# Field-embedding gather, three-layer compressed interaction products, and a dense top network

A Trainium2 kernel in raw Bass, and a series of changes to it. Each change is traced through the code, then its result is given.

The 1024 rows are handled in `NT` = 8 tiles of 128; for each tile Pool gathers 32 field embeddings, splits them into three BF16 parts, and PE transposes them and spreads them through the two banks of `stage`. ACT moves those units to SBUF, except the `rot` units, which DVE reads in place; DVE and Pool form the products in `z` and `z_pool`, and PE contracts them with the layer weights into `acc` over six phases (three layers, two sides). In the first two layers ACT applies the relu into `xk` in PSUM and copies it to `xk_copy` for Pool, which cannot read PSUM, and in the third it applies the relu into `x3` in SBUF, while DVE sums over the embedding dimension. The units that prepare the next tile and the dense layers of the previous tile are interleaved with the current tile's steps, and SP issues the other loads and writes each result row from `y_sb`. The engines are ordered by counting semaphores, and in the loops most thresholds are computed from the tile index `i`.

## The inputs

The reference program's inputs, by name, type and shape:

~~~text
dense_ctx: float32 [1024, 16]
ids: int32 [1024, 32]
tbl_0: float32 [1000, 16]
tbl_1: float32 [1250, 16]
tbl_2: float32 [1000, 16]
tbl_3: float32 [125000, 16]
tbl_4: float32 [1250, 16]
tbl_5: float32 [125000, 16]
tbl_6: float32 [1000, 16]
tbl_7: float32 [1250, 16]
tbl_8: float32 [1250, 16]
tbl_9: float32 [125000, 16]
tbl_10: float32 [12500, 16]
tbl_11: float32 [12500, 16]
tbl_12: float32 [125000, 16]
tbl_13: float32 [1250, 16]
tbl_14: float32 [125000, 16]
tbl_15: float32 [125000, 16]
tbl_16: float32 [12500, 16]
tbl_17: float32 [1250, 16]
tbl_18: float32 [1000, 16]
tbl_19: float32 [12500, 16]
tbl_20: float32 [12500, 16]
tbl_21: float32 [1250, 16]
tbl_22: float32 [1000, 16]
tbl_23: float32 [1250, 16]
tbl_24: float32 [1000, 16]
tbl_25: float32 [1250, 16]
tbl_26: float32 [1000, 16]
tbl_27: float32 [1250, 16]
tbl_28: float32 [12500, 16]
tbl_29: float32 [1250, 16]
tbl_30: float32 [1000, 16]
tbl_31: float32 [1250, 16]
W_top1: float32 [208, 512]
b_top1: float32 [512]
W_top2: float32 [512, 256]
b_top2: float32 [256]
W_top3: float32 [256, 1]
L0_rec_W0: float32 [32, 32, 64]
L0_rec_W1: float32 [32, 64, 64]
L0_rec_W2: float32 [32, 64, 64]
~~~

## The kernel

This version passes the check below.

~~~python
from contextlib import ExitStack
import numpy as np
import concourse.bass as bass
from concourse import mybir
F32 = mybir.dt.float32
BF16 = mybir.dt.bfloat16
I32 = mybir.dt.int32
ALU = mybir.AluOpType
ACT = mybir.ActivationFunctionType
AX_X = mybir.AxisListType.X
B, M, D = 1024, 32, 16
H = 64
P = 128
NT = B // P
SIDES, BLOCKS, ROWS = 2, 2, 32
COLS = D * ROWS
WIDE = BLOCKS * COLS
TILES = M * H // P
TILES0 = 16 * M // P
F1, F2 = 512, 256
NCTX = 16
PARTS = 3
ZIN = 3 * H
K3 = H + NCTX
A, Bs = 0, 1
POOL_TILES = (4, 9, 14)
SLOTS, POOL_SLOTS = 3, 2
EARLY = 20
PHASES = [(0, A), (0, Bs), (1, A), (1, Bs), (2, A), (2, Bs)]
STEPS = {0: TILES0, 1: TILES, 2: TILES}
def phase_start(layer, side):
    return sum(STEPS[l] for l, s in PHASES[: PHASES.index((layer, side))])
STEPS_PER_TILE = sum(STEPS[l] for l, _ in PHASES)
DVE_Z_PER_TILE = SIDES * TILES0 * BLOCKS + 4 * (TILES - len(POOL_TILES))
POOL_Z_PER_TILE = 4 * len(POOL_TILES)
def make_units(first, last):
    at = {}
    def put(layer, side, step, units):
        at.setdefault((layer, side, step), []).extend(units)
    for t in range(1, TILES0):
        for s in (A, Bs):
            put(0, s, t - 1, [("rot", s, t, c) for c in range(BLOCKS)])
    put(0, A, TILES0 - 1, [("rot", Bs, 0, c) for c in range(BLOCKS)])
    x0b = [("x0", Bs, t, c) for t in range(TILES) for c in range(BLOCKS)]
    if not first:
        put(1, A, 3, [("h1", 0), ("h1", 1)])
        put(1, A, 7, [("h2",)])
        put(1, A, 11, [("y",)])
    for n, u in enumerate(x0b):
        put(1, A, 2 + n * 14 // len(x0b), [u])
    if not last:
        put(1, Bs, 3, [("T", 0)])
        put(1, Bs, 4, [("T", 1)])
        for n in range(4):
            put(1, Bs, 7 + n, [("rep", n // 2, n % 2)])
        x0a = [("x0", A, t, c) for t in range(TILES) for c in range(BLOCKS)]
        for n, u in enumerate(x0a[:13]):
            put(2, A, 3 + n, [u])
        for n, u in enumerate(x0a[13:]):
            put(2, Bs, 2 + n * 11 // 19, [u])
        put(2, Bs, 13, [("rot", A, 0, c) for c in range(BLOCKS)])
    return at
def events(first, last):
    at = make_units(first, last)
    out = []
    for layer, side in PHASES:
        for step in range(STEPS[layer]):
            out.append(("step", layer, side, step))
            out += [("unit", u) for u in at.get((layer, side, step), [])]
        out.append(("end", layer, side))
    return out
def units_of(first, last):
    return [e[1] for e in events(first, last) if e[0] == "unit"]
PROLOGUE = ([("T", 0), ("T", 1)] + [("rep", n // 2, n % 2) for n in range(4)]
            + [("x0", A, t, c) for t in range(TILES) for c in range(BLOCKS)] + [("rot", A, 0, c) for c in range(BLOCKS)])
EPILOGUE = [("h1", 0), ("h1", 1), ("h2",), ("y",)]
def act_reads(u):
    return u[0] != "rot"
def count_act(units):
    return sum(act_reads(u) for u in units)
UNITS_FIRST, UNITS_TILE, UNITS_LAST = (len(units_of(*x)) for x in ((True, False), (False, False), (False, True)))
ACT_FIRST, ACT_TILE, ACT_LAST = (count_act(units_of(*x)) for x in ((True, False), (False, False), (False, True)))
assert not (len(PROLOGUE) % 2 or UNITS_FIRST % 2 or UNITS_TILE % 2 or UNITS_LAST % 2)
def units_before(i, first):
    return len(PROLOGUE) if first else i * UNITS_TILE + (len(PROLOGUE) + UNITS_FIRST - UNITS_TILE)
def act_units_before(i, first):
    return count_act(PROLOGUE) if first else i * ACT_TILE + (count_act(PROLOGUE) + ACT_FIRST - ACT_TILE)
def dve_steps():
    return [(l, s, t) for l, s in PHASES for t in range(STEPS[l]) if l == 0 or t not in POOL_TILES]
def dve_z_after(layer, side, step, block=1):
    n = 0
    for l, s, t in dve_steps():
        if l == 0:
            if (l, s, t) == (layer, side, step):
                return n + block + 1
            n += BLOCKS
        else:
            n += 1
            if (l, s, t) == (layer, side, step):
                return n
def pool_steps():
    return [(l, s, t) for l, s in PHASES if l for t in POOL_TILES]
def reuse_wait(steps, n, slots, i):
    if n >= slots:
        l, s, t = steps[n - slots]
        return i * STEPS_PER_TILE + phase_start(l, s) + t + 1
    if isinstance(i, int) and i == 0:
        return None
    l, s, t = steps[n - slots]
    return i * STEPS_PER_TILE + (phase_start(l, s) + t + 1 - STEPS_PER_TILE)
def x0a_taken(i, first, t):
    if first:
        return count_act(PROLOGUE[:PROLOGUE.index(("x0", A, t, BLOCKS - 1)) + 1])
    units = units_of(False, False)
    n = count_act(units[:units.index(("x0", A, t, BLOCKS - 1)) + 1])
    return i * ACT_TILE + (act_units_before(0, False) - ACT_TILE + n)
def x0b_taken(i, first, t, units):
    n = count_act(units[:units.index(("x0", Bs, t, BLOCKS - 1)) + 1])
    return act_units_before(i, first) + n
def t1_before(i):
    n = units_of(False, False).index(("T", 1)) + 1
    return i * UNITS_TILE + (units_before(0, False) - UNITS_TILE + n)
RED_PER_TILE = 8
RED_X1 = {A: 1, Bs: 2}
RED_X2 = {A: 3, Bs: 6}
RED_X3A = 5
def build(nc, ids, ctx_t, tables, sel, ident, w0a, w0b, w0d, w1, w2, wt1, bt1, wt2, bt2, wt3, out):
    with ExitStack() as stack:
        def sb(name, shape, dt=F32):
            return stack.enter_context(nc.sbuf_tensor(name, shape, dt))
        def sem(name):
            return stack.enter_context(nc.semaphore(name))
        sel_sb = sb("sel_sb", [PARTS * M, TILES + 1 + TILES0, P], BF16)
        ident_sb = sb("ident_sb", [P, P], BF16)
        w0_sb = sb("w0_sb", [P, TILES0, H])
        w0d_sb = sb("w0d_sb", [2 * M, H])
        w1_sb = sb("w1_sb", [P, TILES, H])
        w2_sb = sb("w2_sb", [P, TILES, H])
        wt1_sb = sb("wt1_sb", [P, 2, F1])
        wt2_sb = sb("wt2_sb", [P, F1 // P, F2])
        wt3_sb = sb("wt3_sb", [P, F2 // P])
        bt1_sb = sb("bt1_sb", [P, F1 // P])
        bt2_sb = sb("bt2_sb", [P, F2 // P])
        ones = sb("ones", [P, 1])
        idx = sb("idx", [P, M], I32)
        emb = sb("emb", [P, M, D])
        parts = sb("parts", [P, D, PARTS, M], BF16)
        x0t = sb("x0t", [PARTS * M, SIDES * WIDE], BF16)
        x0rep = sb("x0rep", [P, SIDES, TILES, WIDE])
        x0four = sb("x0four", [P, SIDES, WIDE])
        squares = sb("squares", [SIDES * M, WIDE])
        xk_copy = sb("xk_copy", [P, SIDES, WIDE])
        z = sb("z", [P, SLOTS, WIDE])
        z_pool = sb("z_pool", [P, POOL_SLOTS, WIDE])
        x3 = sb("x3", [P, COLS])
        in12 = sb("in12", [P, P])
        in3 = sb("in3", [K3, P])
        h1 = sb("h1", [P, F1 // P, P])
        h2 = sb("h2", [P, F2 // P, P])
        y_sb = sb("y_sb", [1, P])
        w0b_sb = z[:, 0, 0:TILES0 * H].rearrange("p (t k) -> p t k", t=TILES0)
        xk = stack.enter_context(nc.psum_tensor("xk", [P, SIDES, WIDE], F32))
        acc = stack.enter_context(nc.psum_tensor("acc", [P, SIDES, COLS], F32))
        stage = stack.enter_context(nc.psum_tensor("stage", [P, 2, COLS], F32))
        const_in = sem("const_in")
        w0_in = sem("w0_in")
        w_in = sem("w_in")
        idx_in = sem("idx_in")
        ctx_in = sem("ctx_in")
        gathered = sem("gathered")
        ones_set = sem("ones_set")
        split = sem("split")
        w0_ready = sem("w0_ready")
        unit_ready = sem("unit_ready")
        unit_taken = sem("unit_taken")
        z_ready = sem("z_ready")
        z_pool_ready = sem("z_pool_ready")
        step_done = sem("step_done")
        xk_ready = sem("xk_ready")
        xk_copied = sem("xk_copied")
        x3_ready = sem("x3_ready")
        reduced = sem("reduced")
        y_out = sem("y_out")
        block = stack.enter_context(nc.Block())
        def over_tiles(eng, body, tail=1):
            body(0, True, False, False)
            with eng.Fori(1, NT - tail) as i:
                body(i, False, False, False)
            for i in range(NT - tail, NT):
                body(i, False, i == NT - 1, i == NT - 2)
        @block.sync
        def _(sp):
            sp.sem_inc(y_out, 16)
            sp.dma_start(idx[:], ids[0:P, :]).then_inc(idx_in, 16)
            sp.dma_start(sel_sb[:], sel).then_inc(const_in, 16)
            sp.dma_start(ident_sb[:], ident).then_inc(const_in, 16)
            sp.dma_start(w0_sb[:], w0a).then_inc(w0_in, 16)
            sp.dma_start(w0b_sb, w0b).then_inc(w0_in, 16)
            for s in range(SIDES):
                sp.dma_start(w0d_sb[s * M:(s + 1) * M, :], w0d).then_inc(w_in, 16)
            sp.dma_start(w1_sb[:], w1).then_inc(w_in, 16)
            sp.dma_start(w2_sb[:], w2).then_inc(w_in, 16)
            sp.dma_start(wt1_sb[:, 0, :], wt1[0:P, :]).then_inc(w_in, 16)
            sp.dma_start(wt1_sb[0:K3, 1, :], wt1[P:P + K3, :]).then_inc(w_in, 16)
            sp.dma_start(wt2_sb[:], wt2.rearrange("(t p) n -> p t n", p=P)).then_inc(w_in, 16)
            sp.dma_start(wt3_sb[:], wt3).then_inc(w_in, 16)
            sp.dma_start(bt1_sb[:], bt1).then_inc(w_in, 16)
            sp.dma_start(bt2_sb[:], bt2).then_inc(w_in, 16)
            sp.wait_ge(gathered, 16 * M)
            sp.dma_start(idx[:], ids[P:2 * P, :]).then_inc(idx_in, 16)
            def body(i, first, last, before_last):
                units = units_of(first, last)
                if not first:
                    sp.wait_ge(unit_ready, units_before(i, first) + (units.index(("h1", 1)) + 1))
                sp.dma_start(in3[H:K3, :], ctx_t[:, bass.ds(i * P, P)]).then_inc(ctx_in, 16)
                if not first:
                    sp.wait_ge(unit_taken, act_units_before(i, first)
                               + count_act(units[:units.index(("y",)) + 1]))
                    sp.dma_start(out[bass.ds(i - 1, 1), :], y_sb[:]).then_inc(y_out, 16)
                if not last and not before_last:
                    sp.wait_ge(gathered, i * (16 * M) + 32 * M)
                    sp.dma_start(idx[:], ids[bass.ds(i * P + 2 * P, P), :]).then_inc(idx_in, 16)
            over_tiles(sp, body, tail=2)
            sp.wait_ge(unit_taken, act_units_before(NT - 1, False) + ACT_LAST + len(EPILOGUE))
            sp.dma_start(out[NT - 1:NT, :], y_sb[:]).then_inc(y_out, 16)
            sp.wait_ge(y_out, 16 * NT + 16)
        @block.gpsimd
        def _(pool):
            def gathers(tables_now):
                for m in tables_now:
                    pool.indirect_dma_start(
                        out=emb[:, m, :], out_offset=None, in_=tables[m],
                        in_offset=bass.IndirectOffsetOnAxis(ap=idx[:, m:m + 1], axis=0),
                    ).then_inc(gathered, 16)
            def split_parts(j):
                one = ones[:, 0:1].unsqueeze(2).to_broadcast([P, M, D])
                part = [parts[:, :, n, :].rearrange("p d m -> p m d") for n in range(PARTS)]
                pool.wait_ge(gathered, j * (16 * M) + 16 * M)
                pool.tensor_mul(part[0], emb[:], one).then_inc(split, 1)
                pool.wait_ge(split, j * 4 + 1)
                pool.tensor_sub(emb[:], emb[:], part[0]).then_inc(split, 1)
                pool.wait_ge(split, j * 4 + 2)
                pool.tensor_mul(part[1], emb[:], one).then_inc(split, 1)
                pool.wait_ge(split, j * 4 + 3)
                pool.tensor_sub(part[2], emb[:], part[1]).then_inc(split, 1)
            pool.memset(ones[:], 1.0).then_inc(ones_set, 1)
            pool.wait_ge(ones_set, 1)
            pool.wait_ge(idx_in, 16)
            gathers(range(M))
            split_parts(0)
            pool.wait_ge(split, 4)
            pool.wait_ge(idx_in, 32)
            gathers(range(EARLY))
            def body(i, first, last, before_last):
                units = units_of(first, last)
                steps = pool_steps()
                def product(n):
                    layer, side, t = steps[n]
                    if layer == 1:
                        if side == A:
                            pool.wait_ge(unit_taken, x0a_taken(i, first, t))
                        else:
                            pool.wait_ge(unit_taken, x0b_taken(i, first, t, units))
                    pool.wait_ge(xk_copied, i * 4 + PHASES.index((layer, side)) - 1)
                    used = reuse_wait(steps, n, POOL_SLOTS, i)
                    if used is not None:
                        pool.wait_ge(step_done, used)
                    pool.tensor_mul(z_pool[:, n % POOL_SLOTS, :], x0rep[:, side, t, :],
                                    xk_copy[:, side, :]).then_inc(z_pool_ready, 1)
                if not last:
                    gathers(range(EARLY, EARLY + 8))
                product(0)
                if not last:
                    gathers(range(EARLY + 8, EARLY + 10))
                product(1)
                if not last:
                    gathers(range(EARLY + 10, M))
                product(2)
                if not last:
                    j = i + 1
                    if first:
                        pool.wait_ge(unit_ready, 2)
                    else:
                        pool.wait_ge(unit_ready, t1_before(i))
                    split_parts(j)
                    if not before_last:
                        pool.wait_ge(split, i * 4 + 8)
                        pool.wait_ge(idx_in, i * 16 + 48)
                done = 0
                for n in range(3, POOL_Z_PER_TILE):
                    product(n)
                    if not last and not before_last:
                        more = EARLY * (n - 2) // (POOL_Z_PER_TILE - 3)
                        gathers(range(done, more))
                        done = more
            over_tiles(pool, body, tail=2)
        @block.tensor
        def _(pe):
            def free_bank(i, units, n, first, prologue=False):
                if prologue:
                    if n >= 2:
                        pe.wait_ge(unit_taken, n - 1)
                    return
                if n < 2:
                    pe.wait_ge(z_ready, i * DVE_Z_PER_TILE + n + 1)
                    return
                u = units[n - 2]
                if act_reads(u):
                    pe.wait_ge(unit_taken, act_units_before(i, first) + count_act(units[:n - 1]))
                else:
                    _, side, t, c = u
                    pe.wait_ge(z_ready, i * DVE_Z_PER_TILE + dve_z_after(0, side, t, c))
            def make(u, n, waits=None):
                bank = stage[:, n % 2, :]
                if u[0] == "T":
                    bank = bank.bitcast(BF16)
                    for k in range(D // 2):
                        d = u[1] * (D // 2) + k
                        last = pe.transpose(bank[0:PARTS * M, k * P:(k + 1) * P],
                                            parts[:, d, :, :].rearrange("p a m -> p (a m)"), ident_sb[:])
                elif u[0] in ("rep", "x0", "rot"):
                    w = {"rep": TILES, "x0": u[2], "rot": TILES + 1 + u[2]}[u[0]]
                    side, c = u[1], u[-1]
                    at = (side * BLOCKS + c) * COLS
                    last = pe.matmul(bank, sel_sb[:, w, :], x0t[:, at:at + COLS], start=True, stop=True)
                elif u[0] == "h1":
                    for m in range(2 * u[1], 2 * u[1] + 2):
                        o = bank[:, (m % 2) * P:(m % 2 + 1) * P]
                        pe.matmul(o, wt1_sb[:, 0, m * P:(m + 1) * P], in12[:], start=True, stop=False)
                        last = pe.matmul(o, wt1_sb[0:K3, 1, m * P:(m + 1) * P], in3[:], start=False, stop=True)
                elif u[0] == "h2":
                    for m in range(F2 // P):
                        for k in range(F1 // P):
                            last = pe.matmul(bank[:, m * P:(m + 1) * P], wt2_sb[:, k, m * P:(m + 1) * P],
                                             h1[:, k, :], start=(k == 0), stop=(k == F1 // P - 1))
                else:
                    for k in range(F2 // P):
                        last = pe.matmul(bank[0:1, 0:P], wt3_sb[:, k:k + 1], h2[:, k, :],
                                         start=(k == 0), stop=(k == F2 // P - 1))
                last.then_inc(unit_ready, 1)
            def mlp_waits(u, i, taken_before):
                if u == ("h1", 0):
                    pe.wait_ge(reduced, i * RED_PER_TILE)
                    pe.wait_ge(ctx_in, i * 16)
                elif u[0] in ("h2", "y"):
                    pe.wait_ge(unit_taken, taken_before)
            pe.wait_ge(const_in, 32)
            for n, u in enumerate(PROLOGUE):
                if u == ("T", 0):
                    pe.wait_ge(split, 4)
                if n == 2:
                    pe.wait_ge(unit_taken, 2)
                free_bank(0, PROLOGUE, n, True, prologue=True)
                make(u, n)
            pe.wait_ge(w0_ready, 1)
            pe.wait_ge(w_in, 16 * 10)
            def body(i, first, last, before_last):
                units = units_of(first, last)
                n = 0
                pool_n = 0
                for e in events(first, last):
                    if e[0] == "unit":
                        u = e[1]
                        if u == ("T", 0):
                            pe.wait_ge(split, i * 4 + 8)
                        if u == ("rep", 0, 0):
                            pe.wait_ge(unit_taken, act_units_before(i, first)
                                       + count_act(units[:units.index(("T", 1)) + 1]))
                        before = {"h1": None, "h2": ("h1", 1), "y": ("h2",)}
                        if u[0] in before:
                            mlp_waits(u, i, act_units_before(i, first)
                                      + (count_act(units[:units.index(before[u[0]]) + 1]) if before[u[0]] else 0))
                        free_bank(i, units, n, first)
                        make(u, n)
                        n += 1
                        continue
                    if e[0] == "end":
                        continue
                    _, layer, side, t = e
                    w = {0: w0_sb, 1: w1_sb, 2: w2_sb}[layer]
                    if layer == 0 and t == 0:
                        if not first:
                            pe.wait_ge(x3_ready, i * 2 + (side - 1))
                        for c in range(BLOCKS):
                            pe.matmul(acc[c * H:(c + 1) * H, side, :], w0d_sb[side * M:(side + 1) * M, :],
                                      squares[side * M:(side + 1) * M, c * COLS:(c + 1) * COLS],
                                      start=True, stop=False)
                    if layer and t in POOL_TILES:
                        src = z_pool[:, pool_n % POOL_SLOTS, :]
                        pool_n += 1
                        pe.wait_ge(z_pool_ready, i * POOL_Z_PER_TILE + pool_n)
                    else:
                        src = z[:, dve_steps().index((layer, side, t)) % SLOTS, :]
                        pe.wait_ge(z_ready, i * DVE_Z_PER_TILE + dve_z_after(layer, side, t))
                    for c in range(BLOCKS):
                        mm = pe.matmul(acc[c * H:(c + 1) * H, side, :], w[:, t, :],
                                       src[:, c * COLS:(c + 1) * COLS],
                                       start=(layer > 0 and t == 0), stop=(t == STEPS[layer] - 1))
                    mm.then_inc(step_done, 1)
            over_tiles(pe, body)
            taken = act_units_before(NT - 1, False) + ACT_LAST
            for n, u in enumerate(EPILOGUE):
                mlp_waits(u, NT, taken + n)
                if n < 2:
                    pe.wait_ge(unit_taken, taken)
                else:
                    pe.wait_ge(unit_taken, taken + n - 1)
                make(u, n)
        @block.scalar
        def _(act):
            def take(u, bank_n, ready, i):
                bank = stage[:, bank_n % 2, :]
                act.wait_ge(unit_ready, ready)
                if u[0] == "T":
                    src = bank.bitcast(BF16)[0:PARTS * M, :].rearrange("p (d q b) -> p d q b", q=SIDES * BLOCKS, b=ROWS)
                    dst = x0t[:, :].rearrange("p (q d b) -> p d q b", q=SIDES * BLOCKS, b=ROWS)
                    half = D // 2
                    op = act.activation(dst[:, u[1] * half:(u[1] + 1) * half], src, ACT.Copy)
                elif u[0] == "rep":
                    _, side, c = u
                    act.activation(x0four[:, side, c * COLS:(c + 1) * COLS], bank, ACT.Copy)
                    op = act.activation(squares[side * M:(side + 1) * M, c * COLS:(c + 1) * COLS],
                                        bank[side * M:(side + 1) * M, :], ACT.Square)
                elif u[0] == "x0":
                    _, side, t, c = u
                    op = act.activation(x0rep[:, side, t, c * COLS:(c + 1) * COLS], bank, ACT.Copy)
                elif u[0] == "h1":
                    for m in range(2 * u[1], 2 * u[1] + 2):
                        op = act.activation(h1[:, m, :], bank[:, (m % 2) * P:(m % 2 + 1) * P], ACT.Relu,
                                            bias=bt1_sb[:, m:m + 1])
                elif u[0] == "h2":
                    for m in range(F2 // P):
                        op = act.activation(h2[:, m, :], bank[:, m * P:(m + 1) * P], ACT.Relu,
                                            bias=bt2_sb[:, m:m + 1])
                else:
                    act.wait_ge(y_out, i * 16)
                    op = act.activation(y_sb[:], bank[0:1, 0:P], ACT.Copy)
                op.then_inc(unit_taken, 1)
            for n, u in enumerate(PROLOGUE):
                if act_reads(u):
                    take(u, n, n + 1, None)
            def body(i, first, last, before_last):
                units = units_of(first, last)
                n = 0
                for e in events(first, last):
                    if e[0] == "unit":
                        u = e[1]
                        if act_reads(u):
                            if u == ("h1", 0):
                                act.wait_ge(w_in, 16 * 10)
                            take(u, n, units_before(i, first) + (n + 1), i)
                        n += 1
                    elif e[0] == "end":
                        _, layer, side = e
                        act.wait_ge(step_done, i * STEPS_PER_TILE + (phase_start(layer, side) + STEPS[layer]))
                        if layer == 2:
                            if side == Bs:
                                act.wait_ge(reduced, i * RED_PER_TILE + RED_X3A)
                            elif not first:
                                act.wait_ge(reduced, i * RED_PER_TILE)
                            act.activation(x3[:], acc[:, side, :], ACT.Relu).then_inc(x3_ready, 1)
                            continue
                        if layer == 1:
                            act.wait_ge(reduced, i * RED_PER_TILE + RED_X1[side])
                        elif not first:
                            act.wait_ge(reduced, i * RED_PER_TILE + (RED_X2[side] - RED_PER_TILE))
                        for c in range(BLOCKS):
                            for half in range(2):
                                op = act.activation(xk[half * H:(half + 1) * H, side, c * COLS:(c + 1) * COLS],
                                                    acc[c * H:(c + 1) * H, side, :], ACT.Relu)
                        op.then_inc(xk_ready, 1)
                        ph = PHASES.index((layer, side)) + 1
                        act.wait_ge(xk_ready, i * 4 + ph)
                        act.activation(xk_copy[:, side, :], xk[:, side, :], ACT.Copy).then_inc(xk_copied, 1)
            over_tiles(act, body)
            for n, u in enumerate(EPILOGUE):
                take(u, n, units_before(NT - 1, False) + UNITS_LAST + n + 1, NT)
        @block.vector
        def _(dve):
            dve.wait_ge(w0_in, 32)
            dve.tensor_add(w0_sb[:, 0:TILES0 - 1, :], w0_sb[:, 0:TILES0 - 1, :], w0b_sb[:, 0:TILES0 - 1, :])
            dve.tensor_add(w0_sb[0:P - M, TILES0 - 1, :], w0_sb[0:P - M, TILES0 - 1, :],
                           w0b_sb[0:P - M, TILES0 - 1, :]).then_inc(w0_ready, 1)
            dve.wait_ge(w0_ready, 1)
            def sum_12(layer, side):
                lo = (layer - 1) * H
                src = xk[lo:lo + H, side, :].rearrange("p (c d b) -> p c b d", c=BLOCKS, d=D)
                dst = in12[lo:lo + H, side * BLOCKS * ROWS:(side + 1) * BLOCKS * ROWS].rearrange(
                    "p (c b) -> p c b", c=BLOCKS)
                dve.tensor_reduce(dst, src, AX_X, ALU.add).then_inc(reduced, 1)
            def sum_3(side, count):
                dve.wait_ge(x3_ready, count)
                for c in range(BLOCKS):
                    at = (side * BLOCKS + c) * ROWS
                    dve.tensor_reduce(in3[0:H, at:at + ROWS],
                                      x3[c * H:(c + 1) * H, :].rearrange("p (d b) -> p b d", d=D),
                                      AX_X, ALU.add).then_inc(reduced, 1)
            def body(i, first, last, before_last):
                units = units_of(first, last)
                for n, (layer, side, t) in enumerate(dve_steps()):
                    used = reuse_wait(dve_steps(), n, SLOTS, i)
                    if used is not None:
                        dve.wait_ge(step_done, used)
                    if layer == 0:
                        for c in range(BLOCKS):
                            u = ("rot", side, t, c)
                            if u[1:3] == (A, 0):
                                ready = units_before(i, first) + (c - 1)
                                bank = c
                            else:
                                ready = units_before(i, first) + (units.index(u) + 1)
                                bank = units.index(u) % 2
                            dve.wait_ge(unit_ready, ready)
                            if t == 0 and c == 0:
                                dve.wait_ge(unit_taken, x0a_taken(i, first, 0))
                            dve.tensor_mul(z[:, n % SLOTS, c * COLS:(c + 1) * COLS], stage[:, bank, :],
                                           x0four[:, side, c * COLS:(c + 1) * COLS]).then_inc(z_ready, 1)
                    else:
                        if layer == 1:
                            if side == A:
                                dve.wait_ge(unit_taken, x0a_taken(i, first, t))
                            else:
                                dve.wait_ge(unit_taken, x0b_taken(i, first, t, units))
                        if t == 0:
                            dve.wait_ge(xk_copied, i * 4 + PHASES.index((layer, side)) - 1)
                        dve.tensor_mul(z[:, n % SLOTS, :], xk[:, side, :], x0rep[:, side, t, :]).then_inc(z_ready, 1)
                    if (layer, side, t) == (0, Bs, 1) and not first:
                        sum_3(Bs, i * 2)
                    if (layer, t) == (1, 10):
                        if side == A and not first:
                            dve.wait_ge(unit_ready, units_before(i, first) + (units.index(("h1", 1)) + 1))
                        sum_12(1, side)
                    if (layer, side, t) == (2, A, 6) or (layer, side, t) == (2, Bs, 8):
                        sum_12(2, side)
                    if (layer, side, t) == (2, Bs, 5):
                        sum_3(A, i * 2 + 1)
            over_tiles(dve, body)
            sum_3(Bs, 2 * NT)
def kernel(**inputs):
    import ml_dtypes
    import concourse.bacc as bacc
    from concourse.bass_utils import run_bass_kernel_spmd
    f = {k: np.asarray(v) for k, v in inputs.items()}
    row = np.arange(M)
    pick = np.zeros((M, TILES + 1 + TILES0, P), np.float32)
    for p in range(P):
        for t in range(TILES):
            pick[2 * t + p // H, t, p] = 1
        pick[p % M, TILES, p] = 1
        for t in range(TILES0):
            pick[(p + 4 * t + p // M + 1) % M, TILES + 1 + t, p] = 1
    sel = np.concatenate([pick] * PARTS).astype(ml_dtypes.bfloat16)
    s = 4 * np.arange(TILES0)[:, None, None] + np.arange(4)[None, :, None] + 1
    there = (row + s) % M
    here = np.broadcast_to(row, there.shape)
    w0 = f["L0_rec_W0"]
    as_w0 = lambda w: np.ascontiguousarray(w.reshape(TILES0, P, H).transpose(1, 0, 2))
    as_w = lambda w: np.ascontiguousarray(w.reshape(TILES, P, H).transpose(1, 0, 2))
    arrays = {
        "ids": f["ids"],
        "ctx_t": np.ascontiguousarray(f["dense_ctx"].T),
        **{f"tbl_{m}": f[f"tbl_{m}"] for m in range(M)},
        "sel": sel,
        "ident": np.eye(P, dtype=ml_dtypes.bfloat16),
        "w0a": as_w0(w0[here, there]),
        "w0b": as_w0(w0[there, here]),
        "w0d": np.ascontiguousarray(w0[row, row]),
        "w1": as_w(f["L0_rec_W1"]),
        "w2": as_w(f["L0_rec_W2"]),
        "wt1": f["W_top1"],
        "bt1": np.ascontiguousarray(f["b_top1"].reshape(F1 // P, P).T),
        "wt2": f["W_top2"],
        "bt2": np.ascontiguousarray(f["b_top2"].reshape(F2 // P, P).T),
        "wt3": np.ascontiguousarray(f["W_top3"].reshape(F2 // P, P).T),
    }
    nc = bacc.Bacc("TRN2", target_bir_lowering=False, num_devices=1)
    ap = {n: nc.dram_tensor(n, a.shape, mybir.dt.from_np(a.dtype), kind="ExternalInput").ap()
          for n, a in arrays.items()}
    out = nc.dram_tensor("y", (NT, P), F32, kind="ExternalOutput").ap()
    build(nc, ap["ids"], ap["ctx_t"], [ap[f"tbl_{m}"] for m in range(M)], ap["sel"], ap["ident"], ap["w0a"],
          ap["w0b"], ap["w0d"], ap["w1"], ap["w2"], ap["wt1"], ap["bt1"], ap["wt2"], ap["bt2"], ap["wt3"], out)
    r = run_bass_kernel_spmd(nc, [arrays], core_ids=[0])
    return r.results[0]["y"].reshape(B, 1)
~~~

## The check

Each version is built for the chip and then run in the instruction-level simulator with its race detector on. The run must end, and the outputs must be finite and agree with the reference within bounds. A version can fail by a data race (a PSUM bank conflict among them), a semaphore race, a deadlock, NaN or inf, wrong values, a read of memory that it has not written, or a refusal by the build. The simulator fills memory that was never written with NaN and refuses most reads of bytes that still belong to an earlier tile.

## Change 1, to the kernel above

~~~diff
--- before.py
+++ after.py
@@ -141,7 +141,6 @@
         wt3_sb = sb("wt3_sb", [P, F2 // P])
         bt1_sb = sb("bt1_sb", [P, F1 // P])
         bt2_sb = sb("bt2_sb", [P, F2 // P])
-        ones = sb("ones", [P, 1])
         idx = sb("idx", [P, M], I32)
         emb = sb("emb", [P, M, D])
         parts = sb("parts", [P, D, PARTS, M], BF16)
@@ -168,7 +167,6 @@
         idx_in = sem("idx_in")
         ctx_in = sem("ctx_in")
         gathered = sem("gathered")
-        ones_set = sem("ones_set")
         split = sem("split")
         w0_ready = sem("w0_ready")
         unit_ready = sem("unit_ready")
@@ -190,7 +188,6 @@
                 body(i, False, i == NT - 1, i == NT - 2)
         @block.sync
         def _(sp):
-            sp.sem_inc(y_out, 16)
             sp.dma_start(idx[:], ids[0:P, :]).then_inc(idx_in, 16)
             sp.dma_start(sel_sb[:], sel).then_inc(const_in, 16)
             sp.dma_start(ident_sb[:], ident).then_inc(const_in, 16)
@@ -223,7 +220,7 @@
             over_tiles(sp, body, tail=2)
             sp.wait_ge(unit_taken, act_units_before(NT - 1, False) + ACT_LAST + len(EPILOGUE))
             sp.dma_start(out[NT - 1:NT, :], y_sb[:]).then_inc(y_out, 16)
-            sp.wait_ge(y_out, 16 * NT + 16)
+            sp.wait_ge(y_out, 16 * NT)
         @block.gpsimd
         def _(pool):
             def gathers(tables_now):
@@ -233,18 +230,15 @@
                         in_offset=bass.IndirectOffsetOnAxis(ap=idx[:, m:m + 1], axis=0),
                     ).then_inc(gathered, 16)
             def split_parts(j):
-                one = ones[:, 0:1].unsqueeze(2).to_broadcast([P, M, D])
                 part = [parts[:, :, n, :].rearrange("p d m -> p m d") for n in range(PARTS)]
                 pool.wait_ge(gathered, j * (16 * M) + 16 * M)
-                pool.tensor_mul(part[0], emb[:], one).then_inc(split, 1)
+                pool.tensor_copy(part[0], emb[:]).then_inc(split, 1)
                 pool.wait_ge(split, j * 4 + 1)
                 pool.tensor_sub(emb[:], emb[:], part[0]).then_inc(split, 1)
                 pool.wait_ge(split, j * 4 + 2)
-                pool.tensor_mul(part[1], emb[:], one).then_inc(split, 1)
+                pool.tensor_copy(part[1], emb[:]).then_inc(split, 1)
                 pool.wait_ge(split, j * 4 + 3)
                 pool.tensor_sub(part[2], emb[:], part[1]).then_inc(split, 1)
-            pool.memset(ones[:], 1.0).then_inc(ones_set, 1)
-            pool.wait_ge(ones_set, 1)
             pool.wait_ge(idx_in, 16)
             gathers(range(M))
             split_parts(0)
@@ -433,7 +427,8 @@
                         op = act.activation(h2[:, m, :], bank[:, m * P:(m + 1) * P], ACT.Relu,
                                             bias=bt2_sb[:, m:m + 1])
                 else:
-                    act.wait_ge(y_out, i * 16)
+                    if i is not None:
+                        act.wait_ge(y_out, i * 16 - 16)
                     op = act.activation(y_sb[:], bank[0:1, 0:P], ACT.Copy)
                 op.then_inc(unit_taken, 1)
             for n, u in enumerate(PROLOGUE):
@@ -474,7 +469,7 @@
                         act.activation(xk_copy[:, side, :], xk[:, side, :], ACT.Copy).then_inc(xk_copied, 1)
             over_tiles(act, body)
             for n, u in enumerate(EPILOGUE):
-                take(u, n, units_before(NT - 1, False) + UNITS_LAST + n + 1, NT)
+                take(u, n, units_before(NT - 1, False) + UNITS_LAST + n + 1, NT if u[0] == "y" else None)
         @block.vector
         def _(dve):
             dve.wait_ge(w0_in, 32)
~~~

The change removes `ones` and `ones_set`, splits `emb` with `tensor_copy`, drops the initial increment of `y_out` and lowers both waits on it by 16. Two things are to be checked: whether `tensor_copy` into `parts` yields the same BF16 values as the multiplication by one, and whether each remaining `y_out` threshold still covers every earlier DMA out of `y_sb`.

`ones` held 1.0 everywhere, and the Trainium skill's page "GPSIMD Engine Reference" states that the ordinary elementwise path computes in fp32. An fp32 value times 1.0 is that value, so `tensor_copy` hands the same number to the same BF16 write of `part[0]`, and the residual for `part[1]` is the same too. Only `split_parts` read `ones`, and only Pool waited on `ones_set`. Each call still raises `split` four times at the same points, so `j * 4 + 1` to `j * 4 + 3` keep their meaning.

`y_out` now starts at 0. SP adds 16 in `body(i)` from `i` = 1, so before the `y` unit of trip `i` there are `i` − 1 DMAs, worth `i * 16 - 16`; trip 1 waits for 0. The epilogue passes `NT` for `y`: 112, seven DMAs. The `h1` and `h2` units get None, which their branches never read. SP issues each output DMA after `unit_taken` counts a `y` unit that itself waited for all earlier ones, so one is in flight at a time. The final `16 * NT` = 128 counts all eight.

Verdict: it passes the check.

Result: the version passed the check.

## Change 2, to the kernel above

~~~diff
--- before.py
+++ after.py
@@ -190,7 +190,6 @@
                 body(i, False, i == NT - 1, i == NT - 2)
         @block.sync
         def _(sp):
-            sp.sem_inc(y_out, 16)
             sp.dma_start(idx[:], ids[0:P, :]).then_inc(idx_in, 16)
             sp.dma_start(sel_sb[:], sel).then_inc(const_in, 16)
             sp.dma_start(ident_sb[:], ident).then_inc(const_in, 16)
@@ -223,7 +222,7 @@
             over_tiles(sp, body, tail=2)
             sp.wait_ge(unit_taken, act_units_before(NT - 1, False) + ACT_LAST + len(EPILOGUE))
             sp.dma_start(out[NT - 1:NT, :], y_sb[:]).then_inc(y_out, 16)
-            sp.wait_ge(y_out, 16 * NT + 16)
+            sp.wait_ge(y_out, 16 * NT)
         @block.gpsimd
         def _(pool):
             def gathers(tables_now):
@@ -433,7 +432,8 @@
                         op = act.activation(h2[:, m, :], bank[:, m * P:(m + 1) * P], ACT.Relu,
                                             bias=bt2_sb[:, m:m + 1])
                 else:
-                    act.wait_ge(y_out, i * 16)
+                    if i is not None:
+                        act.wait_ge(y_out, i * 16 - 16)
                     op = act.activation(y_sb[:], bank[0:1, 0:P], ACT.Copy)
                 op.then_inc(unit_taken, 1)
             for n, u in enumerate(PROLOGUE):
@@ -474,7 +474,7 @@
                         act.activation(xk_copy[:, side, :], xk[:, side, :], ACT.Copy).then_inc(xk_copied, 1)
             over_tiles(act, body)
             for n, u in enumerate(EPILOGUE):
-                take(u, n, units_before(NT - 1, False) + UNITS_LAST + n + 1, NT)
+                take(u, n, units_before(NT - 1, False) + UNITS_LAST + n + 1, NT if u[0] == "y" else None)
         @block.vector
         def _(dve):
             dve.wait_ge(w0_in, 32)
~~~

The change drops the initial increment of `y_out`, lowers both waits on it by 16, and passes `NT` to `take` in the epilogue only for the `y` unit. Two things are to be checked: whether `i * 16 - 16` counts every earlier DMA out of `y_sb`, in the loop and the epilogue, and whether `16 * NT` is the full total at the end.

With `sp.sem_inc(y_out, 16)` gone, `y_out` starts at 0 and only DMAs out of `y_sb` raise it. SP's `body(0)` issues none; `body(1)` to `body(7)` issue one each, whether inside `Fori` or unrolled. Before ACT writes `y_sb` in trip `i`, `i` − 1 of them precede, worth exactly `i * 16 - 16`: 0 in trip 1, 96 in trip 7. In the epilogue `take` gets `NT` = 8 for the `y` unit and waits for 112, the seven DMAs of the loop. The `h1` and `h2` units get None, and their branches do not touch `i`.

SP starts a DMA out of `y_sb` only after `unit_taken` counts that trip's `y` unit, and ACT wrote that unit only after its own wait on `y_out`. At most one output DMA is therefore in flight, so increments of two never mix, and the full threshold means that the earlier read of `y_sb` has ended.

After the loop SP issues the DMA to `out[NT - 1:NT, :]`, the eighth. Eight times 16 is 128, and `sp.wait_ge(y_out, 16 * NT)` asks for 128, so the program ends after all rows have landed.

Verdict: it passes the check.

Result: the version passed the check.

## Change 3, on top of change 1

~~~diff
--- before.py
+++ after.py
@@ -517,7 +517,7 @@
                             else:
                                 dve.wait_ge(unit_taken, x0b_taken(i, first, t, units))
                         if t == 0:
-                            dve.wait_ge(xk_copied, i * 4 + PHASES.index((layer, side)) - 1)
+                            dve.wait_ge(xk_ready, i * 4 + PHASES.index((layer, side)) - 1)
                         dve.tensor_mul(z[:, n % SLOTS, :], xk[:, side, :], x0rep[:, side, t, :]).then_inc(z_ready, 1)
                     if (layer, side, t) == (0, Bs, 1) and not first:
                         sum_3(Bs, i * 2)
~~~

The change makes the vector engine wait on `xk_ready` instead of `xk_copied` before its first product of a phase in layers 1 and 2. Two things are to be checked: whether the vector and scalar engines' accesses to the `xk` banks may lawfully overlap, and whether `xk_ready` at the same count guarantees that `xk` for that side is fully written.

Each side of `xk` holds 1024 fp32 values per partition, 4 KiB, which is two banks of 2 KiB. At the end of phase `(0, A)` ACT writes side `A`, and its last write raises `xk_ready` to 1. ACT then waits for `xk_ready` to reach 1 and reads `xk[:, side, :]` into `xk_copy`, raising `xk_copied`. DVE at `(1, A)`, step 0, has index 2 in `PHASES`, so in tile 0 it now also waits for `xk_ready` at 1 and reads the same banks over 128 partitions.

One increment releases both reads. DVE's other waits there, `step_done` at 6 and `unit_taken` for a prologue unit, do not include ACT's copy. The Trainium skill's page "PSUM — Partial Sum Buffer" states that two engines reading one bank and quadrant at once collide, reads against reads included. Nothing orders these two, so the copy and the product conflict on the first bank of `xk`.

For contents, ACT is a strict FIFO and only the fourth relu write of a side carries the increment, so the count does mean that the side is written. The values are ready; the bank is not free.

Verdict: it fails with a data race.

Result: the version failed with a data race.

~~~text
PsumBankConflict: PSUM bank conflict (core 0): DVE READ(xk) and the earlier Activation READ(xk) both use PSUM bank 0, partitions 0-31, and nothing orders them: the earlier instruction is Activation instruction #47 and engine DVE is only synchronized with Activation instructions through #46. Two engines may not access one 2048-byte PSUM bank within the same 32-partition quadrant at the same time, reads included and whether or not their bytes overlap (here partitions 0-127 on Activation and 0-127 on DVE): the bank is one single-ported RAM per partition and the hardware does not arbitrate. On trn2 the NEFF runs to completion and NRT reports TRAINIUM_NC_ERROR_TYPE_PSUM_COLLISION (NRT_EXEC_COMPLETED_WITH_ERR, code 1004), a colliding read can return corrupted data and a colliding Activation or DVE write is mostly dropped; measured for every pairing of a PE write, an Activation read or write and a DVE read or write in one block, clean across quadrants and across banks. Order the two with a semaphore wait, or put them on different banks. (neuron-cc's scheduler fences such pairs, in a pass concourse does not run; Tile serializes the accesses to each PSUM bank.)
[cut]
~~~
